# A change to a kernel

A Trainium2 kernel in Tile for eight cores. Each change is traced through the code before it is run; then its result is given, and at the end why.

## The inputs

From the reference program:

~~~python
kernel_name = 'mk_hybrid_d1_jaxref_r8_30f164'
~~~

The reference program's inputs, by name, type and shape, before any split over the cores:

~~~text
L0_attn_a_x: bfloat16 [8, 256, 128]
L0_attn_a_Qw: bfloat16 [128, 128]
L0_attn_a_Kw: bfloat16 [128, 128]
L0_attn_a_Vw: bfloat16 [128, 128]
L0_attn_b_W_DQ: bfloat16 [64, 8]
L0_attn_b_W_UQ: bfloat16 [8, 64]
L0_attn_b_W_DKV: bfloat16 [128, 8]
L0_attn_b_W_UKV: bfloat16 [16, 128]
L0_attn_b_W_QR: bfloat16 [64, 8]
L0_attn_b_W_KR: bfloat16 [64, 8]
L0_attn_b_W_O: bfloat16 [8, 8]
L0_attn_b_q_norm_w: bfloat16 [8]
L0_attn_b_k_norm_w: bfloat16 [8]
L0_ffn_ln1_g: bfloat16 [128]
L0_ffn_ln1_b: bfloat16 [128]
L0_ffn_ln2_g: bfloat16 [128]
L0_ffn_ln2_b: bfloat16 [128]
L0_ffn_wq: bfloat16 [128, 128]
L0_ffn_bq: bfloat16 [128]
L0_ffn_wk: bfloat16 [128, 128]
L0_ffn_bk: bfloat16 [128]
L0_ffn_wv: bfloat16 [128, 128]
L0_ffn_bv: bfloat16 [128]
L0_ffn_wo: bfloat16 [128, 128]
L0_ffn_bo: bfloat16 [128]
L0_ffn_gate_w: bfloat16 [128, 8]
L0_ffn_gate_b: bfloat16 [8]
L0_ffn_w1: bfloat16 [8, 128, 512]
L0_ffn_b1: bfloat16 [8, 512]
L0_ffn_w2: bfloat16 [8, 512, 128]
L0_ffn_b2: bfloat16 [8, 128]
~~~

## The kernel

This version passes the check below.

~~~python
from contextlib import nullcontext
import concourse.tile as tile
from concourse import bass, mybir
F32 = mybir.dt.float32
BF16 = mybir.dt.bfloat16
I32 = mybir.dt.int32
ALU = mybir.AluOpType
ACT = mybir.ActivationFunctionType
AX = mybir.AxisListType
EPS = 1e-5
WARM = (6, 16)
AHEAD = 3
POOL_MASKS = ((2, 3), (0, 1))
FIRST = "c"
BUSY_START = 32
ACT_LN = (1, 0, 1, 0)
HELD = 1
BUSY_A = (0, 0)
BUSY_B = 2
BUSY_0 = 24
BUSY_F = 16
BUSY_H = 0
SPLIT = 6
BUSY_X = 14
DVE_EXPERTS = ((), ())
L_MIN, L_MAX = 1e-30, 1e30
def input_shard_spec():
    return {"L0_attn_a_x": (("core_a", "core_b", "hbm"), None, None)}
def kernel(tc, ins, outs):
    nc = tc.nc
    out = outs[0]
    I = {k.replace("L0_", ""): v for k, v in ins.items()}
    V, S, G, T = nc.vector, nc.scalar, nc.gpsimd, nc.tensor
    with (
        tc.tile_pool(name="const", bufs=1) as cp,
        tc.tile_pool(name="work", bufs=2) as wp,
        tc.tile_pool(name="psB", bufs=4, space=bass.MemoryType.PSUM) as pB,
        tc.tile_pool(name="psY", bufs=2, space=bass.MemoryType.PSUM) as pY,
        tc.tile_pool(name="pss", bufs=1, space=bass.MemoryType.PSUM) as pss,
    ):
        def ct(shape, name, dt=BF16):
            return cp.tile(shape, dt, name=name)
        def wt(shape, name, dt=F32, bufs=None):
            return wp.tile(shape, dt, name=name, tag=name, bufs=bufs)
        def ps_small(t, name, dt=F32):
            return pss.tile([128, 512 if dt == F32 else 1024], dt, name=name, tag="sm%d" % t)
        def ps_y(name):
            return pY.tile([128, 512], F32, name=name, tag="y")
        def ps_big(name):
            return pB.tile([128, 512], F32, name=name, tag="B")
        def row(ap):
            return ap.rearrange("(a f) -> a f", a=1)
        def col(ap):
            return ap.rearrange("(f a) -> f a", a=1)
        blk = tc.block(schedule_with_timeline_sim=True)
        blk.__enter__()
        ones = ct([128, 128], "ones")
        V.memset(ones[:], 1.0)
        ident = ct([128, 128], "ident")
        G.affine_select(out=ident[:], in_=ones[:], pattern=[[1, 128]], compare_op=ALU.is_equal, fill=0.0, base=0, channel_multiplier=-1)
        tri = ct([128, 128], "tri")
        G.affine_select(out=tri[:], in_=ones[:], pattern=[[1, 128]], compare_op=ALU.is_ge, fill=0.0, base=0, channel_multiplier=-1)
        mhalf = ct([128, 1], "mhalf", F32)
        V.memset(mhalf[:], -0.5)
        zer = ct([128, 128], "zer")
        V.memset(zer[:], 0.0)
        bpad = ct([128, 392], "bpad")
        V.memset(bpad[:], 0.0)
        b2 = ct([128, 128], "b2")
        ohp = [ct([128, 128], "ohp%d" % t) for t in range(2)]
        sp, aq = nc.sync, nc.scalar
        xin = ct([128, 2, 128], "xin")
        sp.dma_start(out=xin[:], in_=I["attn_a_x"][0].rearrange("(j p) f -> p j f", p=128))
        qkvw = [ct([128, 128], "aw%d" % i) for i in range(3)]
        for i, n in enumerate(["Qw", "Kw", "Vw"]):
            (aq, sp, aq)[i].dma_start(out=qkvw[i][:], in_=I["attn_a_" + n][:, :])
        colb = ct([128, 4], "colb")
        def load_cols(ns):
            for i, n in ns:
                sp.dma_start(out=colb[:, i:i + 1], in_=col(I["ffn_" + n]))
        w1 = ct([128, 8, 512], "w1")
        def load_w1(hh):
            sp.dma_start(out=w1[:, 4 * hh:4 * hh + 4, :], in_=I["ffn_w1"][4 * hh:4 * hh + 4].rearrange("e h f -> h e f"))
        load_cols([(2, "ln2_g"), (3, "ln2_b")])
        load_w1(0)
        load_cols([(0, "ln1_g"), (1, "ln1_b")])
        fqkv = ct([128, 384], "fqkv")
        for i, n in enumerate(["wq", "wk", "wv"]):
            sp.dma_start(out=fqkv[:, i * 128:(i + 1) * 128], in_=I["ffn_" + n][:, :])
        load_w1(1)
        for i, n in enumerate(["bq", "bk", "bv"]):
            sp.dma_start(out=bpad[0:1, i * 128:(i + 1) * 128], in_=row(I["ffn_" + n]))
        bo_bc = ct([128, 128], "bo_bc")
        sp.dma_start(out=bo_bc[:], in_=row(I["ffn_bo"]).to_broadcast([128, 128]))
        small = {}
        for n, shape, src in [
            ("wdq", [64, 8], I["attn_b_W_DQ"][:, :]), ("wuq", [8, 64], I["attn_b_W_UQ"][:, :]),
            ("wdkv", [128, 8], I["attn_b_W_DKV"][:, :]), ("wuk", [8, 128], I["attn_b_W_UKV"][0:8, :]),
            ("wuv", [8, 128], I["attn_b_W_UKV"][8:16, :]), ("wqr", [64, 8], I["attn_b_W_QR"][:, :]),
            ("wkr", [64, 8], I["attn_b_W_KR"][:, :]), ("wob", [8, 8], I["attn_b_W_O"][:, :]),
        ]:
            small[n] = ct(shape, n)
            sp.dma_start(out=small[n][:], in_=src)
        nrm = ct([2, 8], "nrm")
        sp.dma_start(out=nrm[0:1, :], in_=row(I["attn_b_q_norm_w"]))
        sp.dma_start(out=nrm[1:2, :], in_=row(I["attn_b_k_norm_w"]))
        fwo = ct([128, 128], "fwo")
        sp.dma_start(out=fwo[:], in_=I["ffn_wo"][:, :])
        gw = ct([128, 8], "gw")
        sp.dma_start(out=gw[:], in_=I["ffn_gate_w"][:, :])
        sp.dma_start(out=bpad[0:1, 384:392], in_=row(I["ffn_gate_b"]))
        lsv = ct([128, 98], "lsv", F32)
        marks = {}
        def stats(x, t):
            st = wt([128, 6], "st%d" % t)
            mv = wt([128, 2], "mv%d" % t)
            V.bn_stats(out=st[:], in_=x)
            marks["aggr"] = V.bn_aggr(out=mv[:], in_=st[:]).ins
            return mv
        def rstd(mv, eps, t, act=False):
            if act:
                ln = wt([128, 1], "ln%d" % t)
                S.activation(out=ln[:], in_=mv[:, 1:2], func=ACT.Ln, bias=eps)
                r = wt([128, 1], "r%d" % t, bufs=4)
                marks["ln"] = S.activation(out=r[:], in_=ln[:], func=ACT.Exp, scale=-0.5).ins
                return r
            u = wt([128, 1], "u%d" % t, bufs=4)
            marks["u"] = V.tensor_scalar(out=u[:], in0=mv[:, 1:2], scalar1=eps, scalar2=None, op0=ALU.add).ins
            r = wt([128, 1], "r%d" % t, bufs=4)
            marks["pow"] = G.tensor_tensor(out=r[:], in0=u[:], in1=mhalf[:], op=ALU.pow).ins
            return r
        def center_scale(dst, x, mv, r):
            marks["h"] = V.tensor_scalar(out=dst, in0=x, scalar1=mv[:, 0:1], scalar2=r[:], op0=ALU.subtract, op1=ALU.mult).ins
        def norm1(x, name, t, act):
            mv = stats(x, t)
            h = wt([128, 128], name + str(t), BF16)
            center_scale(h[:], x, mv, rstd(mv, EPS, t, act))
            return h
        def transpose_to(t, dst, h):
            p = ps_small(t, "pT", BF16)
            mark = T.transpose(p[:, 0:128], h, ident[:]).ins
            marks["hT"] = V.tensor_copy(dst, p[:, 0:128]).ins
            return mark
        def safe_PT(t, pt_of, q, ks, scale, causal):
            n = 128 * len(ks)
            s = ps_big("ssafe")
            for i, kk in enumerate(ks):
                T.matmul(s[:, i * 128:(i + 1) * 128], q, kk, start=True, stop=True)
            sb = wt([128, 256], "ssb")
            V.tensor_copy(sb[:, 0:n], s[:, 0:n])
            if causal:
                V.tensor_add(sb[:, n - 128:n], sb[:, n - 128:n], trineg[:])
            m = wt([128, 1], "msafe")
            V.tensor_reduce(out=m[:], in_=sb[:, 0:n], axis=AX.X, op=ALU.max)
            nm = wt([128, 1], "nmsafe")
            V.tensor_scalar(out=nm[:], in0=m[:], scalar1=-scale, scalar2=None, op0=ALU.mult)
            P = wt([128, 256], "Psafe", BF16)
            S.activation(out=P[:, 0:n], in_=sb[:, 0:n], func=ACT.Exp, scale=scale, bias=nm[:])
            for i in range(len(ks)):
                transpose_to(t, pt_of(i), P[:, i * 128:(i + 1) * 128])
        def keep_busy(n, rhs):
            if n:
                p = ps_big("busy")
                for _ in range(n):
                    T.matmul(p[:, 0:128], zer[:], rhs, start=True, stop=True)
        def attn_a(x, safe):
            Va, QK, res = [], [], []
            sc = float(128 ** -0.5)
            for t in range(2):
                h = norm1(x[t], "ha", t, ACT_LN[0])
                hT = wt([128, 128], "hTa", BF16)
                transpose_to(t, hT[:], h[:])
                marks["ha"] = marks["hT"]
                qp = ps_big("qp")
                for i in range(2):
                    T.matmul(qp[:, i * 128:(i + 1) * 128], qkvw[i][:], hT[:], start=True, stop=True)
                T.matmul(qp[:, 256:384], hT[:], qkvw[2][:], start=True, stop=True)
                keep_busy(0 if safe else BUSY_A[0], hT[:])
                qk = wt([128, 2, 128], "QKa", BF16)
                S.copy(qk[:], qp[:, 0:256].rearrange("p (i f) -> p i f", i=2))
                va = wt([128, 129], "Va", BF16)
                G.memset(va[:, 128:129], 1.0)
                V.tensor_copy(va[:, 0:128], qp[:, 256:384])
                Va.append(va)
                QK.append(qk)
                n = 128 * (t + 1)
                PT = wt([128, 256], "PTa", BF16)
                if safe:
                    safe_PT(t, lambda i: PT[:, i * 128:(i + 1) * 128], qk[:, 0, :], [QK[k][:, 1, :] for k in range(t + 1)], sc, True)
                else:
                    s = ps_small(t, "sa")
                    for k in range(t + 1):
                        marks["sa"] = T.matmul(s[:, k * 128:(k + 1) * 128], QK[k][:, 1, :], qk[:, 0, :], start=True, stop=True).ins
                    keep_busy(BUSY_A[1], qk[:, 1, :])
                    marks["PTa"] = S.activation(out=PT[:, 0:n], in_=s[:, 0:n], func=ACT.Exp, scale=sc).ins
                    V.tensor_mul(PT[:, n - 128:n], PT[:, n - 128:n], tri[:])
                o = ps_y("oa")
                for k in range(t + 1):
                    T.matmul(o[:, 0:129], PT[:, k * 128:(k + 1) * 128], Va[k][:], start=(k == 0), stop=(k == t))
                x1 = wt([128, 128], "x1", bufs=4)
                l = lsv[:, t:t + 1]
                V.reciprocal(l, o[:, 128:129])
                if t:
                    n0 = fnorm(res[0], 0, ACT_LN[1])
                    marks["n0"] = marks["h"]
                    marks["hT0"] = marks["hT"]
                with tc.issue_after(marks["u"]) if t else nullcontext():
                    V.scalar_tensor_tensor(out=x1[:], in0=o[:, 0:128], scalar=l, in1=x[t], op0=ALU.mult, op1=ALU.add)
                res.append(x1[:])
            return res, n0
        class Heads:
            def __init__(self, st, causal, slot, safe, t, o=None):
                self.st, self.causal, self.slot, self.safe = st, causal, slot, safe
                self.banks = [list(range(i, 16, 4)) for i in range(4)]
                self.shift = 0.0 if causal else -40.0
                self.PT = wt([128, 2, 16, 128], "PT%d" % t, BF16)
                o = ps_y("o") if o is None else o
                T.matmul(o[:, 0:144], zer[:], mx4[:, 0:2, 0:72], start=True, stop=False, skip_group_check=True)
                self.o = o
                self.ov = o[:, 0:144].rearrange("p (h d) -> p h d", d=9)
                self.left = 0
            def blocks(self, todo, hold=None):
                PT = self.PT
                prev = None
                far = len(todo) > 4
                for slot, st, diag, b in todo:
                    s = ps_big("s")
                    if hold is not None and prev is not None and (self.causal or b >= 2):
                        with tc.issue_after(marks["bd"] if self.causal and b >= HELD else hold):
                            self.st["scores"](s, b, st)
                    else:
                        self.st["scores"](s, b, st)
                    d = PT[:, slot, 4 * b:4 * b + 4, :]
                    src = s[:].rearrange("p (j w) -> p j w", w=128)
                    with tc.issue_after(marks["rb" if b >= HELD else "sq"]) if hold is not None and self.causal else nullcontext():
                        marks["exp"] = S.activation(out=d, in_=src, func=ACT.Exp, scale=float(8 ** -0.5), bias=self.shift).ins
                    if diag:
                        if b in POOL_MASKS[far]:
                            G.affine_select(out=d, in_=d, pattern=[[0, 4], [1, 128]], compare_op=ALU.is_ge, fill=0.0, base=0, channel_multiplier=-1)
                        else:
                            with tc.issue_after(marks["u0"]) if far else nullcontext():
                                V.tensor_mul(d, d, tri[:].unsqueeze(1).to_broadcast([128, 4, 128]))
                    if prev is not None:
                        self.pv(*prev)
                        if not self.causal:
                            self.idle(BUSY_H)
                        elif far and prev[0]:
                            self.idle(BUSY_B)
                    prev = slot, (b,), st["V1"]
                self.pv(*prev)
            def idle(self, n):
                for _ in range(n):
                    T.matmul(self.o[:, 0:128], zer[:], mx4[:, 0, :], start=False, stop=False, skip_group_check=True)
            def safe_blocks(self, sts):
                for b, hs in enumerate(self.banks):
                    for i, h in enumerate(hs):
                        safe_PT(0, lambda k: self.PT[:, k, 4 * b + i, :], self.st["q"](h), [st["k"](h) for st in sts], float(8 ** -0.5), self.causal)
                for k, st in enumerate(sts):
                    self.pv(k, range(4), st["V1"])
            def pv(self, slot, bs, V1):
                for b in bs:
                    for i, h in enumerate(self.banks[b]):
                        T.matmul(self.ov[:, h, :], self.PT[:, slot, 4 * b + i, :], V1[:, h, :], start=False, stop=False, skip_group_check=True)
            def divided(self, dst):
                ov = self.ov
                l = lsv[:, self.slot:self.slot + 16]
                V.reciprocal(l, ov[:, :, 8])
                V.tensor_tensor(out=dst, in0=ov[:, :, 0:8], in1=l.unsqueeze(2).to_broadcast([128, 16, 8]), op=ALU.mult)
        def v1_of(p, t):
            v1 = wt([128, 16, 9], "v1%d" % t, BF16)
            G.memset(v1[:, :, 8:9], 1.0)
            V.tensor_copy(v1[:, :, 0:8], p.rearrange("p (h d) -> p h d", d=8))
            return v1
        hc = [[ct([128, 128], "hc%d%d" % (i, t)) for t in range(2)] for i in range(2)]
        for a in hc:
            for t_ in a:
                G.memset(t_[:, 0:1], 1.0)
        def masked_q(Q, t):
            Qm = wt([128, 4, 128], "Qm%d" % t, BF16)
            V.tensor_mul(Qm[:], Q.unsqueeze(1).to_broadcast([128, 4, 128]), mxg[:])
            return Qm
        def masked_k(K, t, Km=None, between=None):
            made = 0 if Km is None else 1
            Km = wt([128, 4, 128], "Km%d" % t, BF16) if Km is None else Km
            for js in (slice(0, 1), slice(1, 4))[made:]:
                n = js.stop - js.start
                marks["Km"] = V.tensor_mul(Km[:, js, :], K.unsqueeze(1).to_broadcast([128, n, 128]), mx4[:, js, :]).ins
                if js.start == 0:
                    marks["Km0"] = marks["Km"]
                    if between is not None:
                        between()
            return Km
        def masked_by_act(p, name, m, n=4):
            d = wt([128, 4, 128], name, BF16)
            for i in range(n):
                marks["K"] = S.activation(out=d[:, i, :], in_=p, func=ACT.Identity, scale=m[:, i:i + 1]).ins
            return d
        def masked(Qm, Km):
            def scores(s, b, keys):
                for g in range(4):
                    marks["s"] = T.matmul(s[:, g * 128:(g + 1) * 128], keys["k"](b), Qm[:, g, :], start=True, stop=True).ins
            return (lambda h: Qm[:, h // 4, :]), (lambda h: Km[:, h % 4, :]), scores
        def fnorm(x, t, act=False, late=None):
            mv = stats(x, t)
            r0 = rstd(mv, EPS * EPS / (1.0 + EPS), t, act)
            marks["pow%d" % t] = marks["pow"]
            hn = hc[0][t]
            with tc.issue_after(late) if late is not None else nullcontext():
                center_scale(hn[:, 1:128], x[:, 1:128], mv, r0)
            hT = wt([128, 128], "hT%d" % t, BF16)
            marks["pT"] = transpose_to(t, hT[:], hn[:])
            return mv, hT
        def fprep(x, t, C, on_act="", busy=0, act=False, normed=None, defer=False, between=None):
            st = {"x": x}
            mv, hT = normed or fnorm(x, t, act)
            def rest():
                r1 = rstd(mv, EPS, t)
                z = wt([128, 128], "z%d" % t)
                G.tensor_scalar(out=z[:], in0=x, scalar1=mv[:, 0:1], scalar2=r1[:], op0=ALU.subtract, op1=ALU.mult)
                zb = wt([128, 128], "zb%d" % t)
                G.tensor_tensor(out=zb[:], in0=z[:], in1=bo_bc[:], op=ALU.add)
                st["zb"] = zb
            if defer:
                st["rest"] = rest
            else:
                rest()
            qk = ps_small(t, "qk")
            W = C["Wqkv"]
            T.matmul(qk[:, 128:256], W[:, 128:256], hT[:], start=True, stop=True)
            T.matmul(qk[:, 0:128], W[:, 0:128], hT[:], start=True, stop=True)
            T.matmul(qk[:, 256:384], hT[:], W[:, 256:384], start=True, stop=True)
            keep_busy(busy, hT[:])
            def q_part():
                if "q" in on_act:
                    return masked_by_act(qk[:, 0:128], "Qm%d" % t, mgf)
                Q = wt([128, 128], "Q%d" % t, BF16)
                V.tensor_copy(Q[:], qk[:, 0:128])
                return masked_q(Q[:], t)
            def k_part():
                if "k" in on_act:
                    return masked_by_act(qk[:, 128:256], "Km%d" % t, m4f)
                if "d" in on_act:
                    return masked_k(qk[:, 128:256], t)
                Km = masked_by_act(qk[:, 128:256], "Km%d" % t, m4f, 1) if "1" in on_act else None
                K = wt([128, 128], "K%d" % t, BF16)
                marks["K"] = V.tensor_copy(K[:], qk[:, 128:256]).ins
                return masked_k(K[:], t, Km)
            if "c" in on_act:
                QK = wt([128, 2, 128], "QK%d" % t, BF16)
                S.copy(QK[:], qk[:, 0:256].rearrange("p (i f) -> p i f", i=2))
                Qm = masked_q(QK[:, 0, :], t)
                Km = masked_k(QK[:, 1, :], t, None, between)
            elif t:
                Km = k_part()
                Qm = q_part()
            else:
                Qm = q_part()
                Km = k_part()
            st["q"], st["k"], st["scores"] = masked(Qm, Km)
            st["V1"] = v1_of(qk[:, 256:384], t)
            return st
        def fheads(sts, slot, safe, C, setup=None, hold=None):
            ps = []
            for t in range(2):
                hd = Heads(sts[t], False, slot + 16 * t, safe, t)
                if safe:
                    hd.safe_blocks(sts)
                else:
                    for k in range(2):
                        hd.blocks([(k, sts[k], False, b) for b in range(4)], hold if not t and not k else None)
                if t and setup is not None:
                    setup()
                ps.append(fpost(sts[t], hd, t, C))
            return ps
        def fpost(st, hd, t, C):
            x = st["x"]
            on = wt([128, 16, 8], "on%d" % t, BF16)
            hd.divided(on[:])
            oT = wt([128, 128], "oT%d" % t, BF16)
            transpose_to(t, oT[:], on[:].rearrange("p h d -> p (h d)"))
            ap = ps_small(t, "ap")
            T.matmul(ap[:, 0:128], oT[:], fwo[:], start=True, stop=True)
            x2 = wt([128, 128], "x2%d" % t)
            V.tensor_add(x2[:], ap[:, 0:128], st["zb"][:])
            mv = stats(x2[:], t)
            h2 = hc[1][t]
            center_scale(h2[:, 1:128], x2[:, 1:128], mv, rstd(mv, EPS, t))
            acc = wt([128, 128], "acc0%d" % t)
            G.tensor_tensor(out=acc[:], in0=x, in1=x2[:], op=ALU.add)
            h2T = wt([128, 128], "h2T%d" % t, BF16)
            transpose_to(t, h2T[:], h2[:])
            lg = ps_small(t, "lg")
            T.matmul(lg[:, 0:8], h2T[:], C["gwh"][:], start=True, stop=False)
            T.matmul(lg[:, 0:8], h2T[:], C["gwl"][:], start=False, stop=True)
            mx = wt([128, 1], "mx%d" % t)
            V.tensor_reduce(out=mx[:], in_=lg[:, 0:8], axis=AX.X, op=ALU.max)
            eq = wt([128, 8], "eq%d" % t)
            V.scalar_tensor_tensor(out=eq[:], in0=lg[:, 0:8], scalar=mx[:], in1=wgt[:], op0=ALU.is_ge, op1=ALU.mult)
            mx2 = wt([128, 1], "mx2%d" % t)
            V.tensor_reduce(out=mx2[:], in_=eq[:], axis=AX.X, op=ALU.max)
            oh = wt([128, 8], "oh%d" % t)
            V.tensor_scalar(out=oh[:], in0=eq[:], scalar1=mx2[:], scalar2=None, op0=ALU.is_equal)
            G.tensor_scalar(out=ohp[t][:, 0:8], in0=eq[:], scalar1=mx2[:], scalar2=None, op0=ALU.is_equal)
            return h2T, oh, acc, oT, lg
        def moe(t, st, C, dst, warm=0, spare=True):
            h2T, oh, acc, oT, lg = st
            w1s = C["w1s"]
            groups = ((0, 1, 2), (3, 4), (5, 6), (7,)) if t else ((0, 1, 2), (3, 4, 5), (6, 7))
            small_y = {5: t, 6: t, 7: 1 - t} if spare else {}
            in_big = (5, 7) if t and not spare else ()
            mids, ys, sums = {}, {}, [acc]
            def first(ex):
                for exs in groups:
                    if ex == exs[0]:
                        y = ps_small(small_y[ex], "y6") if ex in small_y else ps_big("yb") if ex in in_big else ps_y("y")
                        for i, e in enumerate(exs):
                            ys[e] = y[:, i * 128:(i + 1) * 128]
                mp = ps_big("mp")
                mid = mids[ex] = wt([128, 512], "mid", BF16, bufs=6)
                for c in range(4):
                    T.matmul(mp[:, c * 128:(c + 1) * 128], w1s[:, ex, c, :], h2T[:], start=True, stop=True)
                if ex in DVE_EXPERTS[t]:
                    V.tensor_scalar(out=mid[:], in0=mp[:], scalar1=0.0, scalar2=None, op0=ALU.max)
                else:
                    S.activation(out=mid[:], in_=mp[:], func=ACT.Relu)
            for ex in range(AHEAD):
                first(ex)
                if ex == 0:
                    for _ in range(warm):
                        T.matmul(ys[0], zer[:], oT[:], start=True, stop=True)
            T.matmul(lg[:, 128:256], ohp[t][:], ident[:], start=True, stop=True)
            ohT = wt([128, 128], "ohT%d" % t, BF16)
            S.copy(ohT[:], lg[:, 128:256])
            T.matmul(lg[:, 256:384], ohT[:], b2[:], start=True, stop=True)
            bias = wt([128, 128], "bias%d" % t)
            V.tensor_copy(bias[:], lg[:, 256:384])
            for ex in range(8):
                if ex + AHEAD < 8:
                    first(ex + AHEAD)
                for c in range(4):
                    T.matmul(ys[ex], mids[ex][:, c * 128:(c + 1) * 128], w2[:, ex, c, :], start=(c == 0), stop=(c == 3))
                for exs in groups:
                    if ex == exs[-1]:
                        for e in exs:
                            if e == 7:
                                m = wt([128, 128], "accm")
                                V.tensor_add(m[:], sums[0][:], sums[1][:])
                                V.scalar_tensor_tensor(out=dst, in0=ys[e], scalar=oh[:, e:e + 1], in1=m[:], op0=ALU.mult, op1=ALU.add)
                                continue
                            nacc = wt([128, 128], "acc", bufs=4)
                            if e == 1:
                                V.scalar_tensor_tensor(out=nacc[:], in0=ys[e], scalar=oh[:, e:e + 1], in1=bias[:], op0=ALU.mult, op1=ALU.add)
                                sums.append(nacc)
                            else:
                                V.scalar_tensor_tensor(out=nacc[:], in0=ys[e], scalar=oh[:, e:e + 1], in1=sums[e % 2][:], op0=ALU.mult, op1=ALU.add)
                                sums[e % 2] = nacc
        def bnorm(x, t):
            h = norm1(x, "hb", t, ACT_LN[2] and t == 1)
            hT = wt([128, 128], "hTb%d" % t, BF16)
            transpose_to(t, hT[:], h[:])
            return hT
        def bprep(x, hT, t, B):
            qk = ps_small(t, "qkb")
            T.matmul(qk[:, 0:128], B["q"][:], hT[:], start=True, stop=True)
            marks["qkb"] = T.matmul(qk[:, 128:256], B["k"][:], hT[:], start=True, stop=True).ins
            o = ps_y("o")
            gv = o[:, 144:400]
            T.matmul(gv[:, 0:128], B["g"][:], hT[:], start=True, stop=True)
            T.matmul(gv[:, 128:256], hT[:], B["v"][:], start=True, stop=True)
            sq = wt([128, 256], "sq%d" % t, BF16)
            marks["sq"] = S.activation(out=sq[:], in_=qk[:, 0:256], func=ACT.Square).ins
            marks["bd"] = T.matmul(qk[:, 256:512], bd[:].rearrange("p h d -> p (h d)"), sq[:], start=True, stop=True).ins
            keep_busy((BUSY_0, 0)[t], hT[:])
            rs = {}
            order = (("k", slice(384, 512)), ("q", slice(256, 384)))
            for n, c in order[::-1] if t else order:
                lr = wt([128, 128], "lr%d" % t + n)
                S.activation(out=lr[:], in_=qk[:, c], func=ACT.Ln, scale=0.125, bias=1.1920929e-07)
                rs[n] = wt([128, 128], "rb%d" % t + n)
                marks["rb"] = S.activation(out=rs[n][:], in_=lr[:], func=ACT.Exp, scale=-0.5).ins
            Kn = wt([128, 128], "Kn%d" % t)
            Q = wt([128, 128], "Qb%d" % t, BF16)
            def scaled(n, dst, c, w):
                V.scalar_tensor_tensor(out=dst[:], in0=qk[:, c], scalar=B["nw"][:, w:w + 1], in1=rs[n][:], op0=ALU.mult, op1=ALU.mult)
            both = (("k", Kn, slice(128, 256), 1), ("q", Q, slice(0, 128), 0))
            Ke = wt([128, 128], "Ke%d" % t, BF16)
            if t:
                scaled(*both[1])
                Qm = masked_q(Q[:], t)
                scaled(*both[0])
                V.tensor_add(Ke[:], gv[:, 0:128], Kn[:])
            else:
                with tc.issue_after(marks["aggr"]):
                    scaled(*both[0])
                    scaled(*both[1])
                with tc.issue_after(marks["h"]):
                    V.tensor_add(Ke[:], gv[:, 0:128], Kn[:])
                    Qm = masked_q(Q[:], t)
            q, k, scores = masked(Qm, masked_k(Ke[:], t))
            v1 = v1_of(gv[:, 128:256], t)
            return {"x": x, "o": o, "V1": v1, "q": q, "k": k, "scores": scores}
        def bheads(sts, t, slot, safe):
            hd = Heads(sts[t], True, slot + 16 * t, safe, t, sts[t]["o"])
            if safe:
                hd.safe_blocks(sts[:t + 1])
            else:
                todo = [(t, sts[t], True, b) for b in range(4)]
                if t:
                    far = [(0, sts[0], False, b) for b in range(4)]
                    todo = far[:2] + todo + far[2:]
                hd.blocks(todo, None if t else marks["qkb"])
            tmp = wt([128, 16, 8], "tmpb%d" % t)
            hd.divided(tmp[:])
            x1 = wt([128, 128], "x1%d" % t, bufs=4)
            V.tensor_add(x1[:], tmp[:].rearrange("p h d -> p (h d)"), sts[t]["x"])
            return x1[:]
        bd0 = ct([128, 16, 8], "bd0")
        bd = ct([128, 16, 8], "bd")
        msk4 = ct([128, 4], "msk4")
        mx4 = ct([128, 4, 128], "mx4")
        mg0 = ct([128, 4], "mg0")
        mskg = ct([128, 4], "mskg")
        m4f = ct([128, 4], "m4f", F32)
        mgf = ct([128, 4], "mgf", F32)
        mxg = ct([128, 4, 128], "mxg")
        wgt = ct([128, 8], "wgt", F32)
        w2 = ct([128, 8, 4, 128], "w2")
        def load_late():
            G.memset(b2[:], 0.0)
            for a in ohp:
                G.memset(a[:], 0.0)
            sp.dma_start(out=b2[0:8, :], in_=I["ffn_b2"][:, :])
            for hh in range(2):
                sp.dma_start(out=w2[:, 4 * hh:4 * hh + 4], in_=I["ffn_w2"][4 * hh:4 * hh + 4].rearrange("e (c f) h -> f e c h", c=4))
        def setup_masks():
            G.affine_select(out=bd0[:], in_=ones[:].rearrange("p (h d) -> p h d", d=8), pattern=[[-8, 16], [0, 8]], compare_op=ALU.is_ge, fill=0.0, base=0, channel_multiplier=1)
            G.affine_select(out=bd[:], in_=bd0[:], pattern=[[8, 16], [0, 8]], compare_op=ALU.is_ge, fill=0.0, base=7, channel_multiplier=-1)
            with nc.allow_low_precision("sums of zeros and one one"):
                V.tensor_reduce(out=msk4[:], in_=bd[:, :, 0].rearrange("p (g j) -> p j g", j=4), axis=AX.X, op=ALU.add)
            G.affine_select(out=mg0[:], in_=ones[:, 0:4], pattern=[[-32, 4]], compare_op=ALU.is_ge, fill=0.0, base=0, channel_multiplier=1)
            G.affine_select(out=mskg[:], in_=mg0[:], pattern=[[32, 4]], compare_op=ALU.is_ge, fill=0.0, base=31, channel_multiplier=-1)
            V.tensor_copy(m4f[:], msk4[:])
            V.tensor_copy(mgf[:], mskg[:])
            with tc.issue_after(marks["ln"]) if "ln" in marks else nullcontext():
                S.copy(mxg[:], mskg[:].unsqueeze(2).to_broadcast([128, 4, 128]))
                S.copy(mx4[:], msk4[:].unsqueeze(2).to_broadcast([128, 4, 128]))
            G.iota(wgt[:], pattern=[[-1, 8]], base=8, channel_multiplier=0, allow_small_or_imprecise_dtypes=True)
        def fold(i, name, E, scale=1.0):
            cols = ct([128, 2], name + "c", F32)
            E.tensor_scalar(out=cols[:], in0=colb[:, i:i + 2], scalar1=scale, scalar2=None, op0=ALU.mult)
            A = ct([128, 128], name)
            E.tensor_scalar(out=A[:], in0=ident[:], scalar1=cols[:, 0:1], scalar2=None, op0=ALU.mult)
            E.tensor_scalar(out=A[0:1, 1:128], in0=ones[0:1, 1:128], scalar1=cols[0:1, 0:1], scalar2=-1.0, op0=ALU.mult, op1=ALU.mult)
            E.tensor_copy(A[:, 0:1], colb[:, i + 1:i + 2])
            return A
        def setup_ffn(C):
            A = fold(0, "A1", G, (1.0 + EPS) ** -0.5)
            p = ps_big("fq")
            T.matmul(p[:, 0:384], A[:], fqkv[:], start=True, stop=True)
            W = ct([128, 384], "Wqkv")
            C["Wqkv"] = W
            def add():
                with tc.issue_after(marks["n0"]):
                    V.tensor_add(W[:], p[:, 0:384], bpad[:, 0:384])
            return add
        def setup_gate(C):
            A = C["A2"]
            p = ps_small(1, "gwp")
            T.matmul(p[:, 0:8], A[:], gw[:], start=True, stop=True)
            g32 = ct([128, 8], "g32", F32)
            V.tensor_add(g32[:], p[:, 0:8], bpad[:, 384:392])
            C["gwh"] = ct([128, 8], "gwh")
            V.tensor_copy(C["gwh"][:], g32[:])
            C["gwl"] = ct([128, 8], "gwl")
            V.tensor_sub(C["gwl"][:], g32[:], C["gwh"][:])
        def setup_w1(C, exs, pe="sa", act="PTa"):
            A = C["A2"]
            if "w1s" not in C:
                C["w1s"] = ct([128, 8, 4, 128], "w1s")
            for ex in exs:
                p = ps_big("w1p")
                with tc.issue_after(marks[pe]):
                    for c in range(4):
                        marks["w1p"] = T.matmul(p[:, c * 128:(c + 1) * 128], A[:], w1[:, ex, c * 128:(c + 1) * 128], start=True, stop=True).ins
                with tc.issue_after(marks[act]):
                    S.copy(C["w1s"][:, ex], p[:].rearrange("p (c f) -> p c f", c=4))
        def add_b1(C, es):
            G.dma_start(out=C["w1s"][0:1, es], in_=I["ffn_b1"][es].rearrange("(a e) (c f) -> a e c f", a=1, c=4), accum_op=ALU.add)
        def setup_b():
            def rep16(src, K, name):
                t = ct([K, 16, 8], name)
                V.tensor_copy(t[:], src.unsqueeze(1).to_broadcast([K, 16, 8]))
                return t[:].rearrange("p h d -> p (h d)")
            s = small
            tps = ps_small(1, "tps", BF16)
            T.transpose(tps[0:64, 0:8], s["wuq"][:], ident[0:8, 0:8])
            T.transpose(tps[:, 16:24], s["wuk"][:], ident[0:8, 0:8])
            T.transpose(tps[0:8, 32:40], s["wob"][:], ident[0:8, 0:8])
            T.transpose(tps[0:8, 48:50], nrm[:], ident[0:2, 0:2])
            wuqT = rep16(tps[0:64, 0:8], 64, "wuqT")
            wukT = rep16(tps[:, 16:24], 128, "wukT")
            woT = ct([8, 8], "woT")
            V.tensor_copy(woT[:], tps[0:8, 32:40])
            nrmT = ct([8, 2], "nrmT")
            V.tensor_copy(nrmT[:], tps[0:8, 48:50])
            ups = ps_small(1, "ups")
            T.matmul(ups[:, 0:8], s["wuv"][:], woT[:], start=True, stop=True)
            seli = rep16(ident[0:8, 0:8], 8, "seli")
            T.matmul(ups[:, 16:18], seli, nrmT[:], start=True, stop=True)
            nw = ct([128, 2], "nw", F32)
            V.tensor_copy(nw[:], ups[:, 16:18])
            urep = rep16(ups[:, 0:8], 128, "urep")
            wdkvr = rep16(s["wdkv"][:], 128, "wdkvr")
            maps = {"q": (rep16(s["wdq"][:], 64, "wdqr"), wuqT), "k": (wdkvr, wukT), "v": (wdkvr, urep),
                    "g": (rep16(s["wkr"][:], 64, "wkrr"), rep16(s["wqr"][:], 64, "wqrr"))}
            return nw, maps
        def setup_maps(nw, maps):
            p = ps_y("p_BD")
            cols = {n: slice(i * 128, i * 128 + 128) for i, n in enumerate(maps)}
            with tc.issue_after(marks["s"]):
                for n, (lhsT, rhs) in maps.items():
                    T.matmul(p[:, cols[n]], lhsT, rhs, start=True, stop=True)
            res = {"nw": nw}
            for i, n in enumerate(maps):
                res[n] = ct([128, 128], "BD" + n)
                with tc.issue_after(marks["u"]):
                    V.tensor_mul(res[n][:], p[:, cols[n]], bd[:].rearrange("p h d -> p (h d)"))
            return res
        mine = [ct([128, 128], "mine%d" % t) for t in range(2)]
        trineg = ct([128, 128], "trineg", F32)
        C, B = {}, {}
        xs = [xin[:, t, :] for t in range(2)]
        dsts = [m[:] for m in mine]
        def xo():
            return wt([128, 128], "xo", bufs=2)[:]
        def body(safe):
            keep_busy(0 if safe else BUSY_START, ones[:])
            x, n0 = attn_a(xs, safe)
            if not safe:
                setup_masks()
                with tc.issue_after(marks["ha"]):
                    C["A2"] = fold(2, "A2", V)
                setup_w1(C, range(4))
                with tc.issue_after(marks["w1p"]):
                    add_w = setup_ffn(C)
                load_late()
            if not safe:
                add_w()
                setup_w1(C, range(4, SPLIT))
            n1 = []
            st = [fprep(x[0], 0, C, FIRST, 0 if safe else BUSY_X, normed=n0, defer=True,
                        between=lambda: n1.extend(fnorm(x[1], 1, ACT_LN[1], marks["Km0"])))]
            st.append(fprep(x[1], 1, C, "", normed=n1))
            with tc.issue_after(marks["pow"]):
                st[0]["rest"]()
            if not safe:
                with tc.issue_after(marks["pow1"]):
                    add_b1(C, slice(0, SPLIT))
                kmark = marks["K"]
            if not safe:
                with tc.issue_after(kmark):
                    late = setup_b()
                    setup_gate(C)
            def setup_rest():
                setup_w1(C, range(SPLIT, 8), "s", "exp")
                add_b1(C, slice(SPLIT, 8))
            ps = fheads(st, 2, safe, C, None if safe else setup_rest)
            if not safe:
                B.update(setup_maps(*late))
            y = [xo(), xo()]
            moe(0, ps[0], C, y[0], WARM[0])
            hT = [bnorm(y[0], 0)]
            moe(1, ps[1], C, y[1], spare=False)
            hT.append(bnorm(y[1], 1))
            sb = [bprep(y[t], hT[t], t, B) for t in range(2)]
            x0 = bheads(sb, 0, 34, safe)
            n0 = fnorm(x0, 0)
            marks["u0"] = marks["u"]
            x1 = bheads(sb, 1, 34, safe)
            st = [fprep(x1, 1, C, "d", 0, ACT_LN[3])]
            marks["pT1"] = marks["pT"]
            st.insert(0, fprep(x0, 0, C, "qk", 0 if safe else BUSY_F, False, n0))
            ps = fheads(st, 66, safe, C, None, marks["pT1"])
            moe(0, ps[0], C, dsts[0], WARM[1])
            if not safe:
                flag()
            moe(1, ps[1], C, dsts[1])
        flag_i = ct([1, 1], "flag_i", I32)
        def flag():
            a = wt([128, 98], "fl_a")
            G.tensor_scalar(out=a[:], in0=lsv[:], scalar1=L_MIN, scalar2=None, op0=ALU.is_ge)
            b = wt([128, 98], "fl_b")
            G.tensor_scalar(out=b[:], in0=lsv[:], scalar1=L_MAX, scalar2=None, op0=ALU.is_le)
            G.tensor_tensor(out=b[:], in0=b[:], in1=a[:], op=ALU.mult)
            c = wt([128, 1], "fl_c", BF16)
            V.tensor_reduce(out=c[:], in_=b[:], axis=AX.X, op=ALU.min)
            p = ps_small(0, "fl_p")
            T.matmul(p[0:1, 0:1], c[:], ones[:, 0:1], start=True, stop=True)
            V.tensor_copy(flag_i[:], p[0:1, 0:1])
        S.preload_act_table_set("natural_log_exp_and_others")
        body(False)
        blk.__exit__(None, None, None)
        good = nc.values_load(flag_i[0:1, 0:1], min_val=0, max_val=128, engines=ENGS)
        with tc.If(good < 128, preferred_fallthrough_block=False):
            V.tensor_scalar(out=trineg[:], in0=ones[:], scalar1=0.0, scalar2=None, op0=ALU.mult)
            G.affine_select(out=trineg[:], in_=trineg[:], pattern=[[-1, 128]], compare_op=ALU.is_ge, fill=-1e38, base=0, channel_multiplier=1)
            body(True)
        every = ct([128, 8, 256], "every")
        parts = [every[64 * t:64 * t + 64] for t in range(2)]
        with tc.collective(replica_groups=[list(range(8))], shared_outs=[every[:]], sems=2) as cc:
            for t in range(2):
                cc.remote_dma_broadcast_einops(
                    parts[t].rearrange("q r (s f) -> q r s f", s=2), mine[t].rearrange_multi_partition("(q s) f -> q s f", s=2),
                    remote_sem=cc.sems[t], repeat="R q s f -> S q R s f",
                )
            for t in range(2):
                cc.wait_inc(cc.sems[t], 16, acquire=[parts[t]])
        view = out.rearrange("r (t q s) f -> t q r (s f)", t=2, s=2)
        for t, q in enumerate((nc.sync, nc.scalar)):
            q.dma_start(out=view[t], in_=parts[t])
E_ = mybir.EngineType
ENGS = [E_.PE, E_.Activation, E_.DVE, E_.Pool]
~~~

## The check

Each version is built for the chip and then run in the instruction-level simulator with its race detector on. The run must end, and the outputs must be finite and agree with the reference within bounds. A version can fail by a data race, a semaphore race, a deadlock, NaN or inf, wrong values, a read of memory that it has not written, or a refusal by the build. The simulator fills memory that was never written with NaN and refuses most reads of bytes that still belong to an earlier tile. Tile gives a tile its slot at its first write; tiles of one tag take their slots in the order in which the code first writes them, while other ready work may be reordered; a deadlock over slots is found when the kernel is built. The race detector takes semaphore waits and drains, with what follows from them, as order. Queue order serves between TensorE's matmuls and transposes, except in the row-tile case below; on another engine it does not order a compute instruction's write after an earlier compute instruction's read, whatever the distance. It also counts as data races, when nothing orders them, two engines on one PSUM bank and 32-partition quadrant, reads included; two matmuls from different row tiles of one tiling mode into one bank and quadrant; and two Pool instructions in which different Q7 cores both read or both write the same 16 partitions, the cores being counted from each operand's start partition. A wait on an engine's compute instruction covers its earlier compute instructions. Most reads of SBUF or PSUM bytes last written under another tensor's name are refused, padding included.

## Change 1, to the kernel above

~~~diff
--- before.py
+++ after.py
@@ -433,7 +433,8 @@
             S.copy(ohT[:], lg[:, 128:256])
             T.matmul(lg[:, 256:384], ohT[:], b2[:], start=True, stop=True)
             bias = wt([128, 128], "bias%d" % t)
-            V.tensor_copy(bias[:], lg[:, 256:384])
+            with tc.issue_after(marks["u"]) if not marks["safe"] else nullcontext():
+                V.tensor_copy(bias[:], lg[:, 256:384])
             for ex in range(8):
                 if ex + AHEAD < 8:
                     first(ex + AHEAD)
@@ -634,6 +635,7 @@
         def xo():
             return wt([128, 128], "xo", bufs=2)[:]
         def body(safe):
+            marks["safe"] = safe
             keep_busy(0 if safe else BUSY_START, ones[:])
             x, n0 = attn_a(xs, safe)
             if not safe:
~~~

### Trace

1. Hunk one, in `moe`: the copy `V.tensor_copy(bias[:], lg[:, 256:384])` now sits under `tc.issue_after(marks["u"])` when `marks["safe"]` is false, else under `nullcontext()`. It touches the "bias%d" SBUF tile and the `lg` PSUM tile (tag sm0 or sm1). Hunk two, in `body`: `marks["safe"] = safe`. No shape, tag, index or operand changes.

2. Is `marks["safe"]` written before it is read? `moe` is called only from `body`, and the assignment is its first line. `body(False)` stores False and `body(True)` stores True. Nothing iterates over `marks`; the only membership test is `"ln" in marks`. No KeyError and no stray value.

3. Does the Python parse as meant? The form `with A if cond else B:` picks one context, as `with tc.issue_after(marks["u"]) if t else nullcontext():` does elsewhere. The true branch evaluates `marks["u"]` only in the fast body.

4. What is `marks["u"]` at each fast-path call? `rstd` sets it only when `act` is false, from `V.tensor_scalar(...).ins`, so it is always a VectorE instruction, the same engine as the copy.
 - First `moe(0, ps[0], C, y[0], WARM[0])`: `fheads` has run `fpost` for t=0 and then t=1, each with `rstd(mv, EPS, t)`. The mark is tile 1's `u` from `fpost(1)`. `setup_rest` and `setup_maps` do not set it.
 - First `moe(1, ...)`: `bnorm(y[0], 0)` came between. Its act argument is `ACT_LN[2] and t == 1`, False for t=0, so the mark is the `u` of `bnorm(0)`, which needs the finished `y[0]`.
 - Last-layer `moe(0)` and `moe(1)`: both see the `u` of the second `fpost(1)`; `flag()` sets none.
 Each target is traced before the copy that waits on it.

5. Does the first edge close a cycle through sm0? The copy for t=0 holds `lg` in sm0. The next user is `ps_small(small_y[ex], "y6")` for expert 6 of t=0, tag sm0, first written at ex=6. The awaited `u` needs `Heads` for t=1, `pT` and `ap` in sm1, `x2`, and the statistics. None of these uses sm0, and its "s" and "o" tiles are first written before moe's mp and y tiles in code order. The copy is late, y6 is late, but `u` does not depend on either.

6. Does the second edge close a cycle through sm1? With `spare=False` the `small_y` of the first `moe(1)` is empty; `lg` of t=1 holds sm1 until the bias copy. The awaited `u` of `bnorm(0)` needs all of `moe(0)`. Group heads there are 0, 3 and 6; only 6 is in `{5: 0, 6: 0, 7: 1}`, giving sm0. Key 7 is not a head, so nothing in `moe(0)` or `bnorm(0)` asks for sm1 after `lg` of t=1. `transpose_to(0, ...)` inside `bnorm(0)` uses sm0, after y6. No cycle.

7. Can the delay trap the shared tags? In `moe(1)` the experts' `mid` has 6 slots, tag B four, y two. The copy gates only the e=1 accumulation and what follows. Group (0,1,2) and group (3,4) hold both y slots meanwhile; experts 5 and 7 take tag B through `in_big`. The mp tiles drain through ScalarE Relu without the bias. The first tiles of `moe(0)` that hold y are all earlier in code order and finish through VectorE work that does not wait on `moe(1)`. The wait ends when `y[0]` is done, so the slots come free.

8. Last layer: in `moe(1)` expert 5 takes sm1 and expert 7 takes sm0. The `u` of `fpost(1)` was needed already for `h2`, `h2T` and `lg` of t=1, so that edge adds nothing to `moe(1)`. For `moe(0)` the case is step 5 again.

9. Does the edge remove any synchronisation? It adds a queue-order edge between two VectorE instructions. The copy still reads `lg[:, 256:384]` after the TensorE matmul, and Tile serialises any same-bank pair of two engines within a tensor. The write of y6 in the same bank still waits for release of `lg`. The Trainium skill names a concurrent TensorE write and VectorE read of a bank and quadrant as a collision; that release keeps them apart.

10. The safe body: `nullcontext()` leaves the copy unchanged, so the change adds no edge inside the `If`.

11. Weighing: values, dtypes and buffers are unaltered, and every new edge points back to an earlier VectorE instruction with no slot loop. The riskiest place is the bias copy of the first `moe(1)` waiting on `bnorm(0)`; it is closed by `small_y = {5: t, 6: t, 7: 1 - t}` with the t=0 groups, which leave sm1 alone. The forecast is a pass, with a small remainder for a slot deadlock.

Verdict before the run: it passes the check (chance of passing: 93 in 100).

### Result

The version passed the check.

## Why change 1 passed

A near version deadlocked:

~~~text
concourse.bass_interp.DeadlockException: Deadlock detected!
Tile v11_3694 (needed by I-3695, InstMemset from kernel.py::271) is waiting for a slot of tag 'v11' (without tag= or offset=, a tile's tag is its name) of pool 'work' (bufs=2); all of that tag's slots are held by v11_2022, v11_3072.
Tile v10_3719 (needed by I-3720, InstMemset from kernel.py::271) is waiting for a slot of tag 'v10' (without tag= or offset=, a tile's tag is its name) of pool 'work' (bufs=2); all of that tag's slots are held by v10_1998, v10_3041.
[cut]
~~~

From that version to this one:

~~~diff
--- before.py
+++ after.py
@@ -434,5 +434,5 @@
             T.matmul(lg[:, 256:384], ohT[:], b2[:], start=True, stop=True)
             bias = wt([128, 128], "bias%d" % t)
-            with tc.issue_after(marks["u"]):
+            with tc.issue_after(marks["u"]) if not marks["safe"] else nullcontext():
                 V.tensor_copy(bias[:], lg[:, 256:384])
             for ex in range(8):
@@ -636,4 +636,5 @@
             return wt([128, 128], "xo", bufs=2)[:]
         def body(safe):
+            marks["safe"] = safe
             keep_busy(0 if safe else BUSY_START, ones[:])
             x, n0 = attn_a(xs, safe)
~~~

The edge could most easily break in `body(True)`. There `safe_blocks` calls `safe_PT(0, ...)` for both heads, so head 1's transposes also ask for `ps_small(0, "pT", BF16)`, tag sm0, in a pool with bufs=1. In code order they come after `fpost(0)` has first written `lg` in sm0.

`lg` is freed only after `V.tensor_copy(bias[:], lg[:, 256:384])`. The near version puts that copy behind `marks["u"]`, which at `moe(0)` is the `u` of `fpost(1)`. That `u` needs head 1's output, hence sm0: a cycle. Without the edge, `moe(0)`'s few `lg` steps can be scheduled early, and sm0 comes free.

The printed lines of the message name only later waiters: v11 and v10, each with two slots held. Those are likely the safe body's third `V1` pair, with the first pair still needed by the stuck head and the `bprep` pair behind it. The printed part does not name sm0.

`if not marks["safe"] else nullcontext()` drops the edge there, and `marks["safe"] = safe` selects the body. In `body(False)`, `blocks` takes its scores from `ps_big` and calls no `transpose_to`, so head 1 needs no sm0. The deciding rule, that one tag's tiles are first written in code order, comes from the stated check; the cycle follows from the code.

On a chip. No chip run of this version is shown, and a pass in the simulator leaves that open.

The trace in hindsight. Steps 5 and 10 together decide it: the fast body has no sm0 loop at `moe(0)`, and the safe body keeps its unmodified copy. Step 5's "None of these uses sm0" is right for `body(False)`, the case it treats.

Step 11's "The riskiest place is the bias copy of the first `moe(1)`" ranks only the edges that this version has, all in the fast body, and the pass does not test that ranking; the place that deadlocks without the guard is, by the code, `moe(0)` in `body(True)`, where `safe_PT(0, ...)` makes head 1 use sm0. The trace did not ask why the edge is withheld there.

The pass settles the slot-deadlock doubts of steps 5 to 8 for this build. No step rested on left-out lines.

To carry over. When an issue-order edge delays the last read of a tile in a bufs=1 tag, check in every body that shares the code whether the edge's target needs a later tile of that tag; here the safe path hard-codes slot 0 for both heads.
